# A change to a kernel

A Trainium2 kernel in raw Bass. Each change is traced through the code before it is run; then its result is given, and at the end why.

## The inputs

From the reference program:

~~~python
kernel_name = 'mk_xattn_ffn_d1_seqx_r8_46d9ff'
~~~

The reference program's inputs, by name, type and shape:

~~~text
x: float32 [64, 64, 128]
ctx_2048: float32 [64, 64, 256]
mask_BxS2_fk1: float32 [64, 64]
L0_xattn_W_src: float32 [256, 256]
L0_xattn_b_src: float32 [256]
L0_xattn_W_tgt: float32 [128, 128]
L0_xattn_b_tgt: float32 [128]
L0_xattn_W_out: float32 [128, 256]
L0_xattn_b_out: float32 [128]
L0_ffn_w_gate: float32 [352, 128]
L0_ffn_w_up: float32 [352, 128]
L0_ffn_w_down: float32 [128, 352]
~~~

## The kernel

This version passes the check below. Parts that the changes do not touch are left out, as marked.

~~~python
from contextlib import ExitStack
import concourse.bass as bass
from concourse import mybir
F32 = mybir.dt.float32
BF16 = mybir.dt.bfloat16
ALU = mybir.AluOpType
ACT = mybir.ActivationFunctionType
AX = mybir.AxisListType
P = 128
B, S, D = 64, 64, 128
C = 256
I = 352
H, HD = 8, 16
BLK = 16
TILES = 4
GT = TILES * P
NG = B * S // GT
NT = NG * TILES
PAIRS = H // 2
IP = 384
NB_X, NB_H = D // BLK, I // BLK
WP = 88
WR = I // WP
WBLK = 2 * WR * NB_X
WALL = WBLK + IP // BLK
UNITS = NT // 2
LAG = 7
EPS = 1e-5
BIG = 1e30
FLOOR = 1.0 + 2.0 ** -20
MAGIC = 2.0 ** 22
SIXTH_UP = (1.0 + 2.0 ** -22) / 6.0
TINY, TINY_UP = 1e-12, 1e-12 * (1.0 + 2.0 ** -22)
def on(g):
    return 0 <= g < NG
def evacuations():
    place = {}
    for m in range(NT + LAG + 1):
        if m % TILES == 1 and on(m // TILES + 1):
            place["x", m // TILES + 1] = len(place)
        if 0 <= m - LAG < NT:
            place["h", m - LAG] = len(place)
    return place
def xattn_ffn(nc, x, ctxT, mask_pairs, mask_rows, WsT, bkvq, WtT, WoT, bo, wg, wu, wd, out):
    with ExitStack() as ctx:
        def sb(name, shape, dt=F32):
            return ctx.enter_context(nc.sbuf_tensor(name, shape, dt))
        def sem(name):
            return ctx.enter_context(nc.semaphore(name))
# ... lines 50 to 63 left out
        wdT = sb("wdT", [P, 3, D])
        x_all = sb("x_all", [P, NT, D])
# ... lines 66 to 91 left out
        hh = [sb(f"hh{i}", [P, 2 * NB_H, BLK]) for i in range(2)]
        amh = [sb(f"amh{i}", [P, 2 * NB_H]) for i in range(2)]
        uph = sb("uph", [P, 2 * NB_H])
        ivh = [sb(f"ivh{i}", [P, 2 * NB_H]) for i in range(2)]
        sch = [sb(f"sch{i}", [P, 2 * NB_H]) for i in range(4)]
        wq_y, wq_a, wq_u = (sb(n, [P, WALL, BLK]) for n in ("wq_y", "wq_a", "wq_u"))
        yh, rh = ([w[:, i * 2 * NB_H:(i + 1) * 2 * NB_H, :] for i in range(2)] for w in (wq_y, wq_u))
        hq = [sb(f"hq{i}", [P, 2, IP]) for i in range(2)]
        hT = [sb(f"hT{i}", [P, 3, P]) for i in range(2)]
        sg = [mask_bc[:, 2 * GT + i * I:2 * GT + (i + 1) * I] for i in range(2)]
        uh = mask_bc[:, 2 * GT + 2 * I:2 * GT + 4 * I].rearrange("p (t i) -> p t i", t=2)
        y_out = [mask_bc[:, s * GT:(s + 1) * GT].rearrange("p (t d) -> p t d", t=TILES) for s in range(2)]
        wq_am, wq_nsc, wq_up, wq_iv = (sb(n, [P, WALL]) for n in ("wq_am", "wq_nsc", "wq_up", "wq_iv"))
        warm = sb("warm", [P, TILES])
        a_pair = ctx.enter_context(nc.psum_tensor("a_pair", [P, 2, 512], F32))
        bank = {i: ctx.enter_context(nc.psum_tensor(f"bank{i}", [P, 512], F32)) for i in (0, 1, 4, 5, 6, 7)}
        banks = [a_pair[:, i - 2, :] if i in (2, 3) else bank[i] for i in range(8)]
        s_bank, av_bank, o_bank, w0, w1 = banks[0:4], banks[4], banks[5], banks[6], banks[7]
        gu_bank, ah, d_bank, t_bank = (w0, w1, av_bank), a_pair[:, :, 0:I], o_bank, banks[0:2]
        last_av = banks[1]
        ld_x = [sem(f"ld_x{g}") for g in range(NG)]
        ld_c = [sem(f"ld_c{g}") for g in range(NG)]
        ld_m = [sem(f"ld_m{g}") for g in range(NG)]
        ld_ws, ld_wt, ld_b, ld_o, ld_fw, ld_mb = (sem(n) for n in ("ld_ws", "ld_wt", "ld_b", "ld_o", "ld_fw", "ld_mb"))
        out_d = [sem(f"out_d{s}") for s in range(2)]
        c_zero, c_id, c_sel, c_head, c_bk, mb_zero, v_zero, hq_zero, w_zero, nm_ok, bo_pe, bo_ok = (
            sem(n) for n in ("c_zero", "c_id", "c_sel", "c_head", "c_bk", "mb_zero", "v_zero", "hq_zero",
                             "w_zero", "nm_ok", "bo_pe", "bo_ok"))
        w_t, w_sb, wam_ok, wup_ok, wiv_ok, wy_ok, wa_ok, wu_ok, wr_ok, wq_ok = (
            sem(n) for n in ("w_t", "w_sb", "wam_ok", "wup_ok", "wiv_ok", "wy_ok", "wa_ok", "wu_ok", "wr_ok", "wq_ok"))
        stat1, aggr1, var1, nm1_ok, rstd1, nb1_ok, xn_ok, xb_ok = (
            sem(n) for n in ("stat1", "aggr1", "var1", "nm1_ok", "rstd1", "nb1_ok", "xn_ok", "xb_ok"))
        pe_xnT, pe_k, pe_q, pe_v, pe_s, pe_mm, pe_T, pe_av, pe_rd, pe_o = (
            sem(n) for n in ("pe_xnT", "pe_k", "pe_q", "pe_v", "pe_s", "pe_mm", "pe_T", "pe_av", "pe_rd", "pe_o"))
        xnT_ok, k_ok, qm_ok, v_ok, mx_ok, p_ok, sum_ok, rd_ok, rb_ok, pT_ok, av_ok, updT_ok, x2_ok = (
            sem(n) for n in ("xnT_ok", "k_ok", "qm_ok", "v_ok", "mx_ok", "p_ok", "sum_ok", "rd_ok", "rb_ok", "pT_ok",
                             "av_ok", "updT_ok", "x2_ok"))
        stat2, aggr2, var2, nm2_ok, rstd2, xn2_ok, am2_ok, sc2_ok, up2_ok, iv2_ok, y2_ok, a2_ok, u2_ok, r2_ok, xq_ok = (
            sem(n) for n in ("stat2", "aggr2", "var2", "nm2_ok", "rstd2", "xn2_ok", "am2_ok", "sc2_ok", "up2_ok",
                             "iv2_ok", "y2_ok", "a2_ok", "u2_ok", "r2_ok", "xq_ok"))
        pe_x0, x0_ok, pe_t, t_ok, pe_g, pe_u, pe_dn = (
            sem(n) for n in ("pe_x0", "x0_ok", "pe_t", "t_ok", "pe_g", "pe_u", "pe_dn"))
        sg_ok, h_ok, amh_ok, uph_ok, ivh_ok, sch_ok, yh_ok, ah_ok, uh_ok, rh_ok, hq_ok, yo_ok = (
            sem(n) for n in ("sg_ok", "h_ok", "amh_ok", "uph_ok", "ivh_ok", "sch_ok", "yh_ok", "ah_ok",
                             "uh_ok", "rh_ok", "hq_ok", "yo_ok"))
        x_tiles = x.rearrange("(n p) d -> p n d", p=P)
        out_tiles = out.rearrange("(n p) d -> p n d", p=P)
        cT_halves = ctxT.rearrange("(c p) t -> p c t", p=P)
        t_place = evacuations()
        def tiles(g):
            return slice(g * TILES, (g + 1) * TILES)
        def past(eng, semaphore, value):
            if value > 0:
                eng.wait_ge(semaphore, value)
        block = ctx.enter_context(nc.Block())
        @block.sync
        def _(sp):
            def load_x(g):
                sp.dma_start(x_all[:, tiles(g), :], x_tiles[:, tiles(g), :]).then_inc(ld_x[g], 16)
            def load_c(g):
                past(sp, pe_v, g - 3)
                sp.dma_start(cT[g % 4][:, :, :], cT_halves[:, :, g * GT:(g + 1) * GT]).then_inc(ld_c[g], 16)
            def load_m(g):
                t = slice(g * GT, (g + 1) * GT)
                sp.dma_start(mask_bc[:, t], mask_rows[:, t].to_broadcast([P, GT])).then_inc(ld_m[g], 16)
            def store(g):
                sp.wait_ge(yo_ok, g + 1)
                sp.dma_start(out_tiles[:, tiles(g), :], y_out[g % 2][:, :, :]).then_inc(out_d[g % 2], 16)
            load_x(0)
            load_c(0)
            load_x(1)
            load_m(0)
            sp.wait_ge(mb_zero, 1)
            for p in range(PAIRS):
                sp.dma_start(mask_b[32 * p:32 * p + 2, :, :].rearrange("b n s -> b (n s)"), mask_pairs).then_inc(ld_mb, 16)
            sp.wait_ge(w_zero, 2)
            for r, w in ((0, wg), (1, wu)):
                sp.dma_start(w_all[0:WP, r * WBLK // 2:(r + 1) * WBLK // 2, :].rearrange("p (r n) k -> p r (n k)", r=WR),
                             w.rearrange("(r p) k -> p r k", p=WP)).then_inc(ld_fw, 16)
            sp.dma_start(w_all[:, WBLK:WBLK + NB_H, :].rearrange("p n k -> p (n k)"), wd).then_inc(ld_fw, 16)
            load_c(1)
            load_x(2)
            sp.dma_start(woT[:, :, :], WoT.rearrange("(c p) o -> p c o", p=P)).then_inc(ld_o, 16)
            sp.dma_start(b_out[:, 0, :], bo.to_broadcast([P, D])).then_inc(ld_o, 16)
            load_m(1)
            load_x(3)
            load_c(2)
            load_m(2)
            for g in range(3, NG):
                if g + 1 < NG:
                    load_x(g + 1)
                load_m(g)
                load_c(g)
            for g in range(NG):
                store(g)
            for s in range(2):
                sp.wait_ge(out_d[s], 16 * (NG // 2))
        @block.gpsimd
        def _(pool):
            def rstd1_of(g):
                pool.wait_ge(aggr1, g + 1)
                nc.gpsimd.tensor_scalar(ve1[:, tiles(g)], mv1[:, tiles(g), 1], EPS, 1.0, ALU.add, ALU.mult).then_inc(var1, 1)
                nc.gpsimd.tensor_scalar(nm1[:, tiles(g)], mv1[:, tiles(g), 0], -1.0, 0.0, ALU.mult, ALU.add).then_inc(nm1_ok, 1)
                pool.wait_ge(var1, g + 1)
                nc.gpsimd.tensor_tensor(rs1[:, tiles(g)], ve1[:, tiles(g)], minus_half[:, :], ALU.pow).then_inc(rstd1, 1)
                pool.wait_ge(rstd1, g + 1)
                pool.wait_ge(nm1_ok, g + 1)
                nc.gpsimd.tensor_tensor(nb1[:, tiles(g)], nm1[:, tiles(g)], rs1[:, tiles(g)], ALU.mult).then_inc(nb1_ok, 1)
            def rstd2_of(g):
                pool.wait_ge(aggr2, g + 1)
                nc.gpsimd.tensor_scalar(ve2[:, tiles(g)], mv2[:, tiles(g), 1], EPS, 1.0, ALU.add, ALU.mult).then_inc(var2, 1)
                nc.gpsimd.tensor_scalar(nm2[:, tiles(g)], mv2[:, tiles(g), 0], -1.0, 0.0, ALU.mult, ALU.add).then_inc(nm2_ok, 1)
                pool.wait_ge(var2, g + 1)
                nc.gpsimd.tensor_tensor(rs2[:, tiles(g)], ve2[:, tiles(g)], minus_half[:, :], ALU.pow).then_inc(rstd2, 1)
            def xn2_of(g):
                pool.wait_ge(rstd2, g + 1)
                pool.wait_ge(nm2_ok, g + 1)
                pool.wait_ge(x2_ok, g + 1)
                past(pool, am2_ok, g)
                past(pool, y2_ok, g)
                for j in range(TILES):
                    n = g * TILES + j
                    last = nc.gpsimd.tensor_scalar(xn2[:, j * NB_X:(j + 1) * NB_X, :].rearrange("p n k -> p (n k)"),
                                                   x_all[:, n, :], nm2[:, n:n + 1], rs2[:, n:n + 1], ALU.add, ALU.mult)
                last.then_inc(xn2_ok, 1)
            def scales2_of(g):
                pool.wait_ge(am2_ok, g + 1)
                past(pool, iv2_ok, g)
                nc.gpsimd.tensor_scalar(up2[:, :], am2[:, :], SIXTH_UP, TINY_UP, ALU.mult, ALU.max).then_inc(up2_ok, 1)
                past(pool, xq_ok, g)
                nc.gpsimd.tensor_scalar(sc2[:, :], am2[:, :], -1.0 / 6.0, -TINY, ALU.mult, ALU.min).then_inc(sc2_ok, 1)
            def add_bias(g):
                pool.wait_ge(bo_ok, 1)
                pool.wait_ge(xn_ok, g + 1)
                xs = x_all[:, tiles(g), :]
                nc.gpsimd.tensor_tensor(xs, xs, b_out[:, :, :].to_broadcast([P, TILES, D]), ALU.add).then_inc(xb_ok, 1)
            def expand_reciprocals(g):
                pool.wait_ge(rd_ok, g + 1)
                past(pool, pe_rd, g)
                nc.gpsimd.tensor_copy(rden_bc[:, :, :].rearrange("r j (h d) -> r (j h) d", d=HD),
                                      rden[:, :, :, :].rearrange("r j p e -> r (j p e)").unsqueeze(2).to_broadcast(
                                          [P, TILES * H, HD])).then_inc(rb_ok, 1)
            def y_of(g):
                pool.wait_ge(iv2_ok, g + 1)
                past(pool, r2_ok, g)
                nc.gpsimd.tensor_tensor(y2[:, :, :], xn2[:, :, :],
                                        iv2[:, :].unsqueeze(2).to_broadcast([P, TILES * NB_X, BLK]),
                                        ALU.mult).then_inc(y2_ok, 1)
            def xq_of(g):
                pool.wait_ge(r2_ok, g + 1)
                pool.wait_ge(sc2_ok, g + 1)
                nc.gpsimd.tensor_tensor(xq_all[:, tiles(g), :].rearrange("p t (n k) -> p (t n) k", k=BLK),
                                        r2[:, :, :],
                                        sc2[:, :].unsqueeze(2).to_broadcast([P, TILES * NB_X, BLK]),
                                        ALU.mult).then_inc(xq_ok, 1)
            nc.gpsimd.memset(ident[:, :], 0.0).then_inc(c_zero, 1)
            nc.gpsimd.memset(neg_ident[:, :], 0.0).then_inc(c_zero, 1)
# ... lines 249 to 262 left out
            nc.gpsimd.tensor_scalar(neg_mask[:, tiles(0), :], mask_b[:, tiles(0), :], BIG, -BIG,
                                    ALU.mult, ALU.add).then_inc(nm_ok, 1)
            rstd1_of(1)
            nc.gpsimd.tensor_scalar(neg_mask[:, TILES:, :], mask_b[:, TILES:, :], BIG, -BIG,
                                    ALU.mult, ALU.add).then_inc(nm_ok, 1)
            for i in range(2):
                nc.gpsimd.memset(hq[i][:, :, I:IP], 0.0).then_inc(hq_zero, 1)
            rstd1_of(2)
            add_bias(0)
            def attn_step(k):
# ... lines 273 to 282 left out
                if k == 0:
                    pool.wait_ge(wiv_ok, 1)
                    nc.gpsimd.tensor_tensor(wq_y[:, :, :], w_all[:, :, :],
                                            wq_iv[:, :].unsqueeze(2).to_broadcast([P, WALL, BLK]),
                                            ALU.mult).then_inc(wy_ok, 1)
                if k == 3:
                    pool.wait_ge(wr_ok, 1)
                    nc.gpsimd.tensor_tensor(w_all[:, :, :], wq_u[:, :, :],
                                            wq_nsc[:, :].unsqueeze(2).to_broadcast([P, WALL, BLK]),
                                            ALU.mult).then_inc(wq_ok, 1)
                if on(g4):
                    y_of(g4)
# ... lines 295 to 302 left out
            def y_unit(u):
                i = u % 2
                pool.wait_ge(ivh_ok, u + 1)
                pool.wait_ge(h_ok, 2 * u + 2)
                past(pool, rh_ok, u - 1)
                nc.gpsimd.tensor_tensor(yh[i][:, :, :], hh[i][:, :, :],
                                        ivh[i][:, :].unsqueeze(2).to_broadcast([P, 2 * NB_H, BLK]),
                                        ALU.mult).then_inc(yh_ok, 1)
            def h_scales(u):
                pool.wait_ge(amh_ok, u + 1)
                past(pool, hq_ok, u - 3)
                nc.gpsimd.tensor_scalar(sch[u % 4][:, :], amh[u % 2][:, :], -1.0 / 6.0, -TINY,
                                        ALU.mult, ALU.min).then_inc(sch_ok, 1)
            def hq_unit(u):
                i = u % 2
                pool.wait_ge(rh_ok, u + 1)
                pool.wait_ge(sch_ok, u + 1)
                past(pool, pe_t, t_place["h", 2 * u - 3] + 1 if u >= 2 else 0)
                nc.gpsimd.tensor_tensor(hq[i][:, :, 0:I].rearrange("p t (n k) -> p t n k", k=BLK),
                                        rh[i][:, :, :].rearrange("p (t n) k -> p t n k", t=2),
                                        sch[u % 4][:, :].rearrange("p (t n) -> p t n", t=2).unsqueeze(3).to_broadcast(
                                            [P, 2, NB_H, BLK]),
                                        ALU.mult).then_inc(hq_ok, 1)
            for u in range(UNITS + 2):
                if 0 <= u - 2:
                    hq_unit(u - 2)
                if u == 5:
                    xq_of(NG - 2)
                if u < UNITS:
                    h_scales(u)
                    y_unit(u)
                if u == 0:
                    xq_of(NG - 3)
                if u == 1:
                    scales2_of(NG - 2)
                if u == 2:
                    y_of(NG - 2)
                if u == 5:
                    rstd2_of(NG - 1)
                if u == 6:
                    xn2_of(NG - 1)
                if u == 7:
                    scales2_of(NG - 1)
                if u == 8:
# ... lines 347 to 350 left out
        def _(act):
            def normalise1(g):
                act.wait_ge(nb1_ok, g + 1)
                act.wait_ge(ld_x[g], 16)
                past(act, pe_xnT, g - 1)
                for j in range(TILES):
                    n = g * TILES + j
                    last = nc.scalar.activation(xn[g % 2][:, j, :], x_all[:, n, :], ACT.Identity,
                                                bias=nb1[:, n:n + 1], scale=rs1[:, n:n + 1])
                last.then_inc(xn_ok, 1)
            def v_evac(g):
                s = g % 2
                act.wait_ge(pe_v, g + 1)
                past(act, pe_av, g - 1)
                act.wait_ge(v_zero, 2)
                vp = w0[:, :].rearrange("r (t p e d) -> r t p e d", t=TILES, p=PAIRS, e=2)
                for b in range(2):
                    for e in range(2):
                        last = nc.scalar.copy(val[s][64 * e:64 * e + 64, :, b, :, HD * e:HD * (e + 1)],
                                              vp[64 * b:64 * b + 64, :, :, e, :])
                last.then_inc(v_ok, 1)
            def av_evac(g):
                act.wait_ge(pe_av, g + 1)
                past(act, updT_ok, g)
                nc.scalar.copy(updU[:, :], (av_bank if g < NG - 1 else last_av)[:, :]).then_inc(av_ok, 1)
            def xnT_evac(g):
                act.wait_ge(pe_xnT, g + 1)
                past(act, pe_o, g - 2)
                nc.scalar.copy(xnT[g % 3][:, :], w0[:, :]).then_inc(xnT_ok, 1)
            def k_evac(g, e):
                act.wait_ge(pe_k, g + 1)
                past(act, pe_s, g - 1)
                act.wait_ge(c_bk, 1)
                evac = nc.scalar.activation(k_bd[g % 2][:, e, :], w1[:, :], ACT.Identity,
                                            bias=bk_of[:, e:e + 1], scale=head_of[:, e:e + 1])
                evac.then_inc(k_ok, 1)
            def exp(g, p):
                n = g * PAIRS + p
                act.wait_ge(pe_mm, n + 1)
                past(act, pe_T, n + 1 - 2 * PAIRS)
                past(act, sum_ok, n + 1 - 2 * PAIRS)
                nc.scalar.activation(prob[g % 2][p][:, :, :].rearrange("p j c -> p (j c)"), s_bank[p][:, :], ACT.Exp,
                                     scale=float(HD) ** -0.5).then_inc(p_ok, 1)
            def probT_evac(g, p):
                act.wait_ge(pe_T, g * PAIRS + p + 1)
                past(act, pe_av, g)
                nc.scalar.copy(probT[p][:, :, :].rearrange("p j c -> p (j c)"), s_bank[p][:, :]).then_inc(pT_ok, 1)
            def y2_abs(g):
                act.wait_ge(y2_ok, g + 1)
                past(act, r2_ok, g)
                nc.scalar.activation(a2[:, :, :], y2[:, :, :], ACT.Abs, scale=MAGIC).then_inc(a2_ok, 1)
            def weight_evac(c):
                act.wait_ge(w_t, c + 1)
                if c < 2:
                    nc.scalar.copy(guT[:, c, :], av_bank[:, 0:I]).then_inc(w_sb, 1)
                else:
                    nc.scalar.copy(wdT[:, :, :].rearrange("p c n -> p (c n)"), av_bank[:, 0:IP]).then_inc(w_sb, 1)
            def x0_evac():
                act.wait_ge(pe_x0, 1)
                nc.scalar.copy(xqT[0][:, :], w1[:, :]).then_inc(x0_ok, 1)
            def silu(n):
                act.wait_ge(pe_g, n + 1)
                past(act, h_ok, n - 1)
                nc.scalar.activation(sg[n % 2][:, :], gu_bank[2 * n % 3][:, 0:I], ACT.Silu).then_inc(sg_ok, 1)
            act.dma_start(wsT[:, :, :], WsT.rearrange("(c p) o -> p c o", p=P)).then_inc(ld_ws, 16)
            act.dma_start(b_kvq[:, :], bkvq).then_inc(ld_b, 16)
# ... lines 417 to 420 left out
            def attn_step(k):
# ... lines 422 to 454 left out
                if k == 1:
                    act.wait_ge(wy_ok, 1)
                    nc.scalar.activation(wq_a[:, :, :], wq_y[:, :, :], ACT.Abs, scale=MAGIC).then_inc(wa_ok, 1)
                if on(g4) and g4 < NG - 3:
                    y2_abs(g4)
            for k in range(NG + 1):
                attn_step(k)
            def h_abs(u):
                act.wait_ge(yh_ok, u + 1)
                past(act, rh_ok, u)
                nc.scalar.activation(ah, yh[u % 2][:, :, :].rearrange("p (t n) k -> p t (n k)", t=2), ACT.Abs,
                                     scale=MAGIC).then_inc(ah_ok, 1)
            def xqT_evac(g):
                place = t_place["x", g]
                act.wait_ge(pe_t, place + 1)
                past(act, pe_u, (g - 1) * TILES)
                nc.scalar.copy(xqT[g % 2][:, :], t_bank[place % 2][:, :]).then_inc(t_ok, 1)
            def hT_evac(n):
                place = t_place["h", n]
                act.wait_ge(pe_t, place + 1)
                past(act, pe_dn, n - 1)
                nc.scalar.copy(hT[n % 2][:, :, :].rearrange("p c t -> p (c t)"),
                               t_bank[place % 2][:, 0:IP]).then_inc(t_ok, 1)
            for m in range(NT + LAG + 1):
                if m < NT:
                    silu(m)
                if m == 0:
                    av_evac(NG - 1)
                if m % TILES == 1 and on(m // TILES + 1):
                    xqT_evac(m // TILES + 1)
                if m == 0:
                    y2_abs(NG - 3)
                if m == 8:
                    y2_abs(NG - 2)
                if m == 19:
                    y2_abs(NG - 1)
                if 0 <= m - LAG < NT:
                    hT_evac(m - LAG)
                if m % 2 and 0 <= (m - 3) // 2 < UNITS:
                    h_abs((m - 3) // 2)
        @block.vector
        def _(dve):
            nc.vector.memset(mask_b[:, :, :], 0.0).then_inc(mb_zero, 1)
            nc.vector.memset(w_all[64:P, 0:WBLK, :], 0.0).then_inc(w_zero, 1)
            nc.vector.memset(w_all[:, WBLK + NB_H:WALL, :], 0.0).then_inc(w_zero, 1)
            def stats(g, st, mv, st_ok, ag_ok):
                for j in range(TILES):
                    n = g * TILES + j
                    last = nc.vector.bn_stats(st[:, n, :], x_all[:, n, :])
                last.then_inc(st_ok, 1)
                dve.wait_ge(st_ok, g + 1)
                for j in range(TILES):
                    n = g * TILES + j
                    last = nc.vector.bn_aggr(mv[:, n, :], st[:, n, :])
                last.then_inc(ag_ok, 1)
            def stats1(g):
                dve.wait_ge(ld_x[g], 16)
                stats(g, st1, mv1, stat1, aggr1)
            def stats2(g):
                dve.wait_ge(x2_ok, g + 1)
                stats(g, st2, mv2, stat2, aggr2)
            def q_masked(g):
                dve.wait_ge(pe_q, g + 1)
                dve.wait_ge(ld_m[g], 16)
                if g == 0:
                    dve.wait_ge(ld_b, 16)
                past(dve, pe_s, g - 1)
                nc.vector.scalar_tensor_tensor(out=q_m[g % 2][:, :], in0=w0[:, :], scalar=b_q,
                                               in1=mask_bc[:, g * GT:(g + 1) * GT],
                                               op0=ALU.add, op1=ALU.mult).then_inc(qm_ok, 1)
            def row_max(g, p):
                n = g * PAIRS + p
                dve.wait_ge(pe_s, g + 1)
                past(dve, pe_mm, n + 1 - PAIRS)
                nc.vector.tensor_reduce(mx[p][:, :, :].rearrange("r j e -> r (j e)"),
                                        s_bank[p][:, :].rearrange("r (h s) -> r h s", s=S),
                                        AX.X, ALU.max).then_inc(mx_ok, 1)
            def row_sum(g, p):
                dve.wait_ge(p_ok, g * PAIRS + p + 1)
                past(dve, rd_ok, g)
                nc.vector.tensor_reduce(den[:, :, p, :], prob[g % 2][p][:, :, :].rearrange("r j (e s) -> r j e s", e=2),
                                        AX.X, ALU.add).then_inc(sum_ok, 1)
            def reciprocals(g):
                dve.wait_ge(sum_ok, (g + 1) * PAIRS)
                past(dve, rb_ok, g)
                nc.vector.reciprocal(rden[:, :, :, :], den[:, :, :, :]).then_inc(rd_ok, 1)
            def update(g):
                dve.wait_ge(av_ok, g + 1)
                dve.wait_ge(pe_rd, g + 1)
                past(dve, pe_o, g)
                nc.vector.tensor_tensor(updT[:, :], o_bank[:, :], updU[:, :], ALU.mult).then_inc(updT_ok, 1)
            def x2_add(g):
                dve.wait_ge(pe_o, g + 1)
                dve.wait_ge(xb_ok, g + 1)
                xs = x_all[:, tiles(g), :]
                nc.vector.tensor_tensor(xs, o_bank[:, :].rearrange("p (t d) -> p t d", t=TILES), xs, ALU.add).then_inc(x2_ok, 1)
            def block_max(g):
                dve.wait_ge(xn2_ok, g + 1)
                past(dve, up2_ok, g)
                past(dve, sc2_ok, g)
                nc.vector.tensor_reduce(am2[:, :], xn2[:, :, :], AX.X, ALU.max,
                                        apply_absolute_value=True).then_inc(am2_ok, 1)
            def block_reciprocal(g):
                dve.wait_ge(up2_ok, g + 1)
                past(dve, y2_ok, g)
                nc.vector.reciprocal(iv2[:, :], up2[:, :]).then_inc(iv2_ok, 1)
            def s3_round(g):
                dve.wait_ge(a2_ok, g + 1)
                dve.wait_ge(y2_ok, g + 1)
                nc.vector.scalar_tensor_tensor(out=u2[:, :, :], in0=a2[:, :, :], scalar=FLOOR * MAGIC, in1=y2[:, :, :],
                                               op0=ALU.max, op1=ALU.add).then_inc(u2_ok, 1)
                dve.wait_ge(u2_ok, g + 1)
                past(dve, xq_ok, g)
                nc.vector.scalar_tensor_tensor(out=r2[:, :, :], in0=a2[:, :, :], scalar=FLOOR * MAGIC, in1=u2[:, :, :],
                                               op0=ALU.max, op1=ALU.subtract).then_inc(r2_ok, 1)
            def weights_scales():
                dve.wait_ge(ld_fw, 16 * 3)
                dve.wait_ge(w_zero, 2)
                nc.vector.tensor_reduce(wq_am[:, :], w_all[:, :, :], AX.X, ALU.max,
                                        apply_absolute_value=True).then_inc(wam_ok, 1)
                dve.wait_ge(wam_ok, 1)
                nc.vector.tensor_scalar(wq_up[:, :], wq_am[:, :], SIXTH_UP, TINY_UP, ALU.mult, ALU.max).then_inc(wup_ok, 1)
                nc.vector.tensor_scalar(wq_nsc[:, :], wq_am[:, :], -1.0 / 6.0, -TINY, ALU.mult, ALU.min).then_inc(wam_ok, 1)
                dve.wait_ge(wup_ok, 1)
                nc.vector.reciprocal(wq_iv[:, :], wq_up[:, :]).then_inc(wiv_ok, 1)
            def weights_round():
                dve.wait_ge(wa_ok, 1)
                nc.vector.scalar_tensor_tensor(out=wq_u[:, :, :], in0=wq_a[:, :, :], scalar=FLOOR * MAGIC,
                                               in1=wq_y[:, :, :], op0=ALU.max, op1=ALU.add).then_inc(wu_ok, 1)
                dve.wait_ge(wu_ok, 1)
                nc.vector.scalar_tensor_tensor(out=wq_u[:, :, :], in0=wq_a[:, :, :], scalar=FLOOR * MAGIC,
                                               in1=wq_u[:, :, :], op0=ALU.max, op1=ALU.subtract).then_inc(wr_ok, 1)
            dve.wait_ge(c_id, 3)
            for p in range(1, PAIRS):
                nc.vector.tensor_copy(sel[32 * p:32 * p + 2, :, :], sel[0:2, :, :]).then_inc(c_sel, 1)
            nc.vector.tensor_reduce(head_of[:, :], ident[:, :].rearrange("r (q e d) -> r e q d", e=2, d=HD),
                                    AX.XY, ALU.add).then_inc(c_head, 1)
            stats1(0)
            dve.wait_ge(c_head, 1)
            dve.wait_ge(ld_b, 16)
            nc.vector.tensor_scalar(bk_of[:, :], head_of[:, :], b_k, None, ALU.mult).then_inc(c_bk, 1)
            stats1(1)
            def attn_step(k):
# ... lines 598 to 610 left out
                if k == 0:
                    dve.wait_ge(bo_pe, 1)
                    dve.wait_ge(ld_o, 32)
                    nc.vector.tensor_tensor(b_out[:, 0, :], o_bank[:, 0:D], b_out[:, 0, :], ALU.add).then_inc(bo_ok, 1)
                    weights_scales()
                    stats1(2)
# ... lines 617 to 637 left out
            def h_product(n):
                u, t = n // 2, n % 2
                dve.wait_ge(sg_ok, n + 1)
                dve.wait_ge(pe_u, n + 1)
                past(dve, yh_ok, u - 1)
                nc.vector.tensor_tensor(hh[u % 2][:, t * NB_H:(t + 1) * NB_H, :].rearrange("p n k -> p (n k)"),
                                        gu_bank[(2 * n + 1) % 3][:, 0:I], sg[n % 2][:, :], ALU.mult).then_inc(h_ok, 1)
            def h_max(u):
                dve.wait_ge(h_ok, 2 * u + 2)
                past(dve, sch_ok, u - 1)
                nc.vector.tensor_reduce(amh[u % 2][:, :], hh[u % 2][:, :, :], AX.X, ALU.max,
                                        apply_absolute_value=True).then_inc(amh_ok, 1)
            def h_reciprocal(u):
                dve.wait_ge(amh_ok, u + 1)
                past(dve, ivh_ok, u)
                nc.vector.tensor_scalar(uph[:, :], amh[u % 2][:, :], SIXTH_UP, TINY_UP, ALU.mult, ALU.max).then_inc(uph_ok, 1)
                dve.wait_ge(uph_ok, u + 1)
                past(dve, yh_ok, u - 1)
                nc.vector.reciprocal(ivh[u % 2][:, :], uph[:, :]).then_inc(ivh_ok, 1)
            def h_round(u):
                i = u % 2
                dve.wait_ge(ah_ok, u + 1)
                dve.wait_ge(yh_ok, u + 1)
                past(dve, rh_ok, u)
                nc.vector.scalar_tensor_tensor(out=uh, in0=ah, scalar=FLOOR * MAGIC,
                                               in1=yh[i][:, :, :].rearrange("p (t n) k -> p t (n k)", t=2),
                                               op0=ALU.max, op1=ALU.add).then_inc(uh_ok, 1)
                dve.wait_ge(uh_ok, u + 1)
                past(dve, hq_ok, u - 1)
                nc.vector.scalar_tensor_tensor(out=rh[i][:, :, :].rearrange("p (t n) k -> p t (n k)", t=2), in0=ah,
                                               scalar=FLOOR * MAGIC, in1=uh,
                                               op0=ALU.max, op1=ALU.subtract).then_inc(rh_ok, 1)
            def residual(g):
                dve.wait_ge(pe_dn, (g + 1) * TILES)
                past(dve, out_d[g % 2], 16 * (g // 2))
                nc.vector.tensor_tensor(y_out[g % 2][:, :, :], d_bank[:, :].rearrange("p (t d) -> p t d", t=TILES),
                                        x_all[:, tiles(g), :], ALU.add).then_inc(yo_ok, 1)
            for m in range(NT + LAG + 2):
                if m < NT:
                    h_product(m)
                if m < NT and (m - LAG) % TILES == 0 and on((m - LAG) // TILES - 1):
                    residual((m - LAG) // TILES - 1)
                if m == 0:
                    s3_round(NG - 3)
                if m % 2 == 0 and 0 <= m // 2 - 2 < UNITS:
                    h_round(m // 2 - 2)
                if m % 2 and m < NT:
                    h_max(m // 2)
                    h_reciprocal(m // 2)
                if m == 0:
                    update(NG - 1)
                if m == 3:
                    x2_add(NG - 1)
                if m == 4:
                    block_max(NG - 2)
                if m == 6:
                    block_reciprocal(NG - 2)
                if m == 9:
                    s3_round(NG - 2)
                if m == 11:
                    stats2(NG - 1)
                if m == 15:
                    block_max(NG - 1)
                if m == 17:
                    block_reciprocal(NG - 1)
                if m == 20:
                    s3_round(NG - 1)
                if m >= NT and (m - LAG) % TILES == 0 and on((m - LAG) // TILES - 1):
                    residual((m - LAG) // TILES - 1)
        @block.tensor
        def _(pe):
            def bias_of_values():
                pe.wait_ge(ld_o, 32)
                pe.wait_ge(ld_b, 16)
                nc.tensor.matmul(o_bank[:, 0:D], b_v.to_broadcast([P, P]), woT[:, 1, :],
                                 start=True, stop=True).then_inc(bo_pe, 1)
            def scores(g):
                s = g % 2
                pe.wait_ge(qm_ok, g + 1)
                pe.wait_ge(k_ok, 2 * g + 2)
                pe.wait_ge(nm_ok, 1 if g == 0 else 2)
                pe.wait_ge(c_sel, PAIRS - 1)
                past(pe, pT_ok, g * PAIRS)
                for p in range(PAIRS):
                    r = slice(32 * p, 32 * p + 2)
                    nc.tensor.matmul(s_bank[p][:, :], sel[r, :, :].rearrange("r b s -> r (b s)"),
                                     neg_mask[r, tiles(g), :].unsqueeze(2).to_broadcast([2, TILES, 2, S]),
# ... lines 725 to 734 left out
            def minus_max(g, p):
                pe.wait_ge(mx_ok, g * PAIRS + p + 1)
                nc.tensor.matmul(s_bank[p][:, :], neg_ident[:, :],
                                 mx[p][:, :, :].rearrange("r j e -> r (j e)").unsqueeze(2).to_broadcast([P, 2 * TILES, S]),
                                 start=False, stop=True, skip_group_check=True).then_inc(pe_mm, 1)
            def prob_transpose(g, p):
                pe.wait_ge(p_ok, g * PAIRS + p + 1)
                for j in range(TILES):
                    last = nc.tensor.transpose(s_bank[p][:, j * P:(j + 1) * P], prob[g % 2][p][:, j, :], ident[:, :])
                last.then_inc(pe_T, 1)
# ... lines 745 to 757 left out
            def spread_reciprocals(g):
                pe.wait_ge(rb_ok, g + 1)
                past(pe, x2_ok, g)
                pe.wait_ge(bo_ok, 1)
                for j in range(TILES):
                    last = nc.tensor.transpose(o_bank[:, j * P:(j + 1) * P], rden_bc[:, j, :], ident[:, :])
                last.then_inc(pe_rd, 1)
            def xn_transpose(g):
                pe.wait_ge(xn_ok, g + 1)
                past(pe, v_ok, g)
                for j in range(TILES):
                    last = nc.tensor.transpose(w0[:, j * P:(j + 1) * P], xn[g % 2][:, j, :], ident[:, :])
                last.then_inc(pe_xnT, 1)
            def k_project(g):
                pe.wait_ge(ld_ws, 16)
                pe.wait_ge(ld_c[g], 16)
                past(pe, k_ok, 2 * g)
                for c in range(2):
                    last = nc.tensor.matmul(w1[:, :], wsT[:, c, 0:D], cT[g % 4][:, c, :], start=(c == 0), stop=(c == 1))
                last.then_inc(pe_k, 1)
            def q_project(g):
                pe.wait_ge(ld_wt, 16)
                pe.wait_ge(xnT_ok, g + 1)
                nc.tensor.matmul(w0[:, :], wtT[:, :], xnT[g % 3][:, :], start=True, stop=True).then_inc(pe_q, 1)
            def v_project(g, half):
                pe.wait_ge(qm_ok, g + 1)
                for j in (2 * half, 2 * half + 1):
                    for c in range(2):
                        last = nc.tensor.matmul(w0[:, j * P:(j + 1) * P], cT[g % 4][:, c, j * P:(j + 1) * P],
                                                wsT[:, c, D:2 * D], start=(c == 0), stop=(c == 1))
                if half:
                    last.then_inc(pe_v, 1)
            def out_project(g):
                pe.wait_ge(updT_ok, g + 1)
                for j in range(TILES):
                    t = slice(j * P, (j + 1) * P)
                    nc.tensor.matmul(o_bank[:, t], xnT[g % 3][:, t], woT[:, 0, :], start=True, stop=False)
                    last = nc.tensor.matmul(o_bank[:, t], updT[:, t], woT[:, 1, :], start=False, stop=True)
                last.then_inc(pe_o, 1)
# ... lines 797 to 810 left out
            def x0_transpose():
                pe.wait_ge(xq_ok, 1)
                pe.wait_ge(k_ok, 2 * NG)
                for j in range(TILES):
                    last = nc.tensor.transpose(w1[:, j * P:(j + 1) * P], xq_all[:, j, :], ident[:, :])
                last.then_inc(pe_x0, 1)
            def xq_transpose(g):
                place = t_place["x", g]
                pe.wait_ge(xq_ok, g + 1)
                pe.wait_ge(pT_ok, NT)
                past(pe, t_ok, place - 1)
                for j in range(TILES):
                    last = nc.tensor.transpose(t_bank[place % 2][:, j * P:(j + 1) * P], xq_all[:, g * TILES + j, :], ident[:, :])
                last.then_inc(pe_t, 1)
            def gate_up(n):
                g, j = n // TILES, n % TILES
# ... lines 827 to 831 left out
                if n == 1:
                    pe.wait_ge(av_ok, NG - 1)
                if g > 0:
                    pe.wait_ge(t_ok, t_place["x", g] + 1)
                past(pe, h_ok, n - 1)
                nc.tensor.matmul(gu_bank[2 * n % 3][:, 0:I], xqT[g % 2][:, t], guT[:, 0, :],
                                 start=True, stop=True).then_inc(pe_g, 1)
                past(pe, sg_ok, n)
                nc.tensor.matmul(gu_bank[(2 * n + 1) % 3][:, 0:I], xqT[g % 2][:, t], guT[:, 1, :],
                                 start=True, stop=True).then_inc(pe_u, 1)
            def h_transpose(n):
                place, u = t_place["h", n], n // 2
                pe.wait_ge(hq_ok, u + 1)
                pe.wait_ge(hq_zero, 2)
                past(pe, t_ok, place - 1)
                for c in range(3):
                    last = nc.tensor.transpose(t_bank[place % 2][:, c * P:(c + 1) * P],
                                               hq[u % 2][:, n % 2, c * P:(c + 1) * P], ident[:, :])
                last.then_inc(pe_t, 1)
            def down(n):
                g, j = n // TILES, n % TILES
                pe.wait_ge(t_ok, t_place["h", n] + 1)
                if j == 0:
                    past(pe, yo_ok, g)
                    pe.wait_ge(x2_ok, NG)
                    pe.wait_ge(w_sb, 3)
                for c in range(3):
                    last = nc.tensor.matmul(d_bank[:, j * P:(j + 1) * P], hT[n % 2][:, c, :], wdT[:, c, :],
                                            start=(c == 0), stop=(c == 2))
                last.then_inc(pe_dn, 1)
            pe.wait_ge(c_id, 3)
            def attn_step(k):
                g1, g2, g3 = k, k - 1, k - 2
                if on(g2):
                    scores(g2)
                if on(g3):
                    attend(g3)
                    spread_reciprocals(g3)
                if k == 0:
                    k_project(0)
# ... lines 872 to 918 left out
def kernel(x, ctx_2048, mask_BxS2_fk1, L0_xattn_W_src, L0_xattn_b_src, L0_xattn_W_tgt, L0_xattn_b_tgt,
# ... lines 920 to 941 left out
    args = [nc.dram_tensor(f"in_{n}", a.shape, mybir.dt.from_np(a.dtype), kind="ExternalInput").ap()
            for n, a in arrays.items()]
    out = nc.dram_tensor("out_y", (B * S, D), F32, kind="ExternalOutput").ap()
# ... lines 945 to 948 left out
~~~

## The check

Each version is built for the chip and then run in the instruction-level simulator with its race detector on. The run must end, and the outputs must be finite and agree with the reference within bounds. A version can fail by a data race, a semaphore race, a deadlock, NaN or inf, wrong values, a read of memory that it has not written, or a refusal by the build. The simulator fills memory that was never written with NaN and refuses most reads of bytes that still belong to an earlier tile. The race detector takes semaphore waits and drains, with what follows from them, as order. Queue order serves between TensorE's matmuls and transposes, except in the row-tile case below; on another engine it does not order a compute instruction's write after an earlier compute instruction's read, whatever the distance. It also counts as data races, when nothing orders them, two engines on one PSUM bank and 32-partition quadrant, reads included; two matmuls from different row tiles of one tiling mode into one bank and quadrant; and two Pool instructions in which different Q7 cores both read or both write the same 16 partitions, the cores being counted from each operand's start partition. A wait on an engine's compute instruction covers its earlier compute instructions. Most reads of SBUF or PSUM bytes last written under another tensor's name are refused, padding included.

## Change 1, to the kernel above

~~~diff
--- before.py
+++ after.py
@@ -24,6 +24,8 @@
 WBLK = 2 * WR * NB_X
 WALL = WBLK + IP // BLK
 UNITS = NT // 2
+LAST_U = UNITS - 1
+D_BY_ACT = (NG - 3, NG - 2)
 LAG = 7
 EPS = 1e-5
 BIG = 1e30
@@ -109,6 +111,7 @@
         s_bank, av_bank, o_bank, w0, w1 = banks[0:4], banks[4], banks[5], banks[6], banks[7]
         gu_bank, ah, d_bank, t_bank = (w0, w1, av_bank), a_pair[:, :, 0:I], o_bank, banks[0:2]
         last_av = banks[1]
+        at_bank, last_d = (w1, av_bank), w0
         ld_x = [sem(f"ld_x{g}") for g in range(NG)]
         ld_c = [sem(f"ld_c{g}") for g in range(NG)]
         ld_m = [sem(f"ld_m{g}") for g in range(NG)]
@@ -131,9 +134,12 @@
                              "iv2_ok", "y2_ok", "a2_ok", "u2_ok", "r2_ok", "xq_ok"))
         pe_x0, x0_ok, pe_t, t_ok, pe_g, pe_u, pe_dn = (
             sem(n) for n in ("pe_x0", "x0_ok", "pe_t", "t_ok", "pe_g", "pe_u", "pe_dn"))
-        sg_ok, h_ok, amh_ok, uph_ok, ivh_ok, sch_ok, yh_ok, ah_ok, uh_ok, rh_ok, hq_ok, yo_ok = (
+        sg_ok, h_ok, amh_ok, uph_ok, ivh_ok, sch_ok, yh_ok, ah_ok, uh_ok, rh_ok, hq_ok, d_ok = (
             sem(n) for n in ("sg_ok", "h_ok", "amh_ok", "uph_ok", "ivh_ok", "sch_ok", "yh_ok", "ah_ok",
-                             "uh_ok", "rh_ok", "hq_ok", "yo_ok"))
+                             "uh_ok", "rh_ok", "hq_ok", "d_ok"))
+        yt_ok, at_ok, ut_ok, rt_ok = (sem(n) for n in ("yt_ok", "at_ok", "ut_ok", "rt_ok"))
+        hqt_ok = [sem(f"hqt_ok{t}") for t in range(2)]
+        yo_ok = [sem(f"yo_ok{g}") for g in range(NG)]
         x_tiles = x.rearrange("(n p) d -> p n d", p=P)
         out_tiles = out.rearrange("(n p) d -> p n d", p=P)
         cT_halves = ctxT.rearrange("(c p) t -> p c t", p=P)
@@ -155,8 +161,12 @@
                 t = slice(g * GT, (g + 1) * GT)
                 sp.dma_start(mask_bc[:, t], mask_rows[:, t].to_broadcast([P, GT])).then_inc(ld_m[g], 16)
             def store(g):
-                sp.wait_ge(yo_ok, g + 1)
+                sp.wait_ge(yo_ok[g], 1)
                 sp.dma_start(out_tiles[:, tiles(g), :], y_out[g % 2][:, :, :]).then_inc(out_d[g % 2], 16)
+            def store_last(part, t):
+                sp.wait_ge(yo_ok[NG - 1], part)
+                sp.dma_start(out_tiles[:, NT - TILES + t.start:NT - TILES + t.stop, :],
+                             y_out[1][:, t, :]).then_inc(out_d[1], 16)
             load_x(0)
             load_c(0)
             load_x(1)
@@ -182,10 +192,12 @@
                     load_x(g + 1)
                 load_m(g)
                 load_c(g)
-            for g in range(NG):
+            for g in range(NG - 1):
                 store(g)
-            for s in range(2):
-                sp.wait_ge(out_d[s], 16 * (NG // 2))
+            store_last(1, slice(0, TILES - 1))
+            store_last(2, slice(TILES - 1, TILES))
+            sp.wait_ge(out_d[0], 16 * (NG // 2))
+            sp.wait_ge(out_d[1], 16 * (NG // 2 + 1))
         @block.gpsimd
         def _(pool):
             def rstd1_of(g):
@@ -323,14 +335,40 @@
                                         sch[u % 4][:, :].rearrange("p (t n) -> p t n", t=2).unsqueeze(3).to_broadcast(
                                             [P, 2, NB_H, BLK]),
                                         ALU.mult).then_inc(hq_ok, 1)
+            def y_tile(t):
+                pool.wait_ge(ivh_ok, UNITS)
+                pool.wait_ge(h_ok, NT)
+                pool.wait_ge(rh_ok, LAST_U - 1)
+                b = slice(t * NB_H, (t + 1) * NB_H)
+                nc.gpsimd.tensor_tensor(yh[1][:, b, :], hh[1][:, b, :],
+                                        ivh[1][:, b].unsqueeze(2).to_broadcast([P, NB_H, BLK]), ALU.mult).then_inc(yt_ok, 1)
+            def hq_first_tile():
+                pool.wait_ge(rt_ok, 1)
+                pool.wait_ge(sch_ok, UNITS)
+                pool.wait_ge(pe_t, t_place["h", NT - 5] + 1)
+                nc.gpsimd.tensor_tensor(hq[1][:, 0, 0:I].rearrange("p (n k) -> p n k", k=BLK), rh[1][:, 0:NB_H, :],
+                                        sch[LAST_U % 4][:, 0:NB_H].unsqueeze(2).to_broadcast([P, NB_H, BLK]),
+                                        ALU.mult).then_inc(hqt_ok[0], 1)
+            def residual_sum(g):
+                pool.wait_ge(d_ok, D_BY_ACT.index(g) + 1)
+                ys = y_out[g % 2][:, :, :]
+                nc.gpsimd.tensor_tensor(ys, ys, x_all[:, tiles(g), :], ALU.add).then_inc(yo_ok[g], 1)
             for u in range(UNITS + 2):
-                if 0 <= u - 2:
+                if 0 <= u - 2 < LAST_U:
                     hq_unit(u - 2)
                 if u == 5:
                     xq_of(NG - 2)
                 if u < UNITS:
                     h_scales(u)
+                if u < LAST_U:
                     y_unit(u)
+                if u == LAST_U:
+                    y_tile(0)
+                    y_tile(1)
+                if u == UNITS + 1:
+                    hq_first_tile()
+                    residual_sum(D_BY_ACT[0])
+                    residual_sum(D_BY_ACT[1])
                 if u == 0:
                     xq_of(NG - 3)
                 if u == 1:
@@ -475,7 +513,18 @@
                 past(act, pe_dn, n - 1)
                 nc.scalar.copy(hT[n % 2][:, :, :].rearrange("p c t -> p (c t)"),
                                t_bank[place % 2][:, 0:IP]).then_inc(t_ok, 1)
+            def abs_tile(t):
+                act.wait_ge(yt_ok, t + 1)
+                act.wait_ge(h_ok, NT)
+                nc.scalar.activation(at_bank[t][:, 0:I], yh[1][:, t * NB_H:(t + 1) * NB_H, :].rearrange("p n k -> p (n k)"),
+                                     ACT.Abs, scale=MAGIC).then_inc(at_ok, 1)
+            def down_evac(g):
+                act.wait_ge(pe_dn, (g + 1) * TILES)
+                past(act, out_d[g % 2], 16 * (g // 2))
+                nc.scalar.copy(y_out[g % 2][:, :, :].rearrange("p t d -> p (t d)"), d_bank[:, :]).then_inc(d_ok, 1)
             for m in range(NT + LAG + 1):
+                if m >= NT and (m - LAG - 1) % TILES == 0 and (m - LAG - 1) // TILES - 1 in D_BY_ACT:
+                    down_evac((m - LAG - 1) // TILES - 1)
                 if m < NT:
                     silu(m)
                 if m == 0:
@@ -490,8 +539,11 @@
                     y2_abs(NG - 1)
                 if 0 <= m - LAG < NT:
                     hT_evac(m - LAG)
-                if m % 2 and 0 <= (m - 3) // 2 < UNITS:
+                if m % 2 and 0 <= (m - 3) // 2 < LAST_U:
                     h_abs((m - 3) // 2)
+                if m == 2 * LAST_U + 3:
+                    abs_tile(0)
+                    abs_tile(1)
         @block.vector
         def _(dve):
             nc.vector.memset(mask_b[:, :, :], 0.0).then_inc(mb_zero, 1)
@@ -671,16 +723,47 @@
                 dve.wait_ge(pe_dn, (g + 1) * TILES)
                 past(dve, out_d[g % 2], 16 * (g // 2))
                 nc.vector.tensor_tensor(y_out[g % 2][:, :, :], d_bank[:, :].rearrange("p (t d) -> p t d", t=TILES),
-                                        x_all[:, tiles(g), :], ALU.add).then_inc(yo_ok, 1)
+                                        x_all[:, tiles(g), :], ALU.add).then_inc(yo_ok[g], 1)
+            def residual_last(t):
+                dve.wait_ge(pe_dn, NT - TILES + t.stop)
+                dve.wait_ge(out_d[1], 16 * (NG // 2 - 1))
+                nc.vector.tensor_tensor(y_out[1][:, t, :],
+                                        last_d[:, t.start * D:t.stop * D].rearrange("p (t d) -> p t d", d=D),
+                                        x_all[:, NT - TILES + t.start:NT - TILES + t.stop, :],
+                                        ALU.add).then_inc(yo_ok[NG - 1], 1)
+            def round_tile(t):
+                b = slice(t * NB_H, (t + 1) * NB_H)
+                dve.wait_ge(at_ok, t + 1)
+                dve.wait_ge(yt_ok, t + 1)
+                dve.wait_ge(rh_ok, LAST_U)
+                nc.vector.scalar_tensor_tensor(out=uh[:, t, :], in0=at_bank[t][:, 0:I], scalar=FLOOR * MAGIC,
+                                               in1=yh[1][:, b, :].rearrange("p n k -> p (n k)"),
+                                               op0=ALU.max, op1=ALU.add).then_inc(ut_ok, 1)
+                dve.wait_ge(ut_ok, t + 1)
+                dve.wait_ge(hq_ok, LAST_U - 1)
+                nc.vector.scalar_tensor_tensor(out=rh[1][:, b, :].rearrange("p n k -> p (n k)"), in0=at_bank[t][:, 0:I],
+                                               scalar=FLOOR * MAGIC, in1=uh[:, t, :],
+                                               op0=ALU.max, op1=ALU.subtract).then_inc(rt_ok, 1)
+            def hq_last_tile():
+                dve.wait_ge(rt_ok, 2)
+                dve.wait_ge(sch_ok, UNITS)
+                dve.wait_ge(pe_t, t_place["h", NT - 5] + 1)
+                nc.vector.tensor_tensor(hq[1][:, 1, 0:I].rearrange("p (n k) -> p n k", k=BLK), rh[1][:, NB_H:, :],
+                                        sch[LAST_U % 4][:, NB_H:].unsqueeze(2).to_broadcast([P, NB_H, BLK]),
+                                        ALU.mult).then_inc(hqt_ok[1], 1)
             for m in range(NT + LAG + 2):
                 if m < NT:
                     h_product(m)
-                if m < NT and (m - LAG) % TILES == 0 and on((m - LAG) // TILES - 1):
+                if (m - LAG) % TILES == 0 and 0 <= (m - LAG) // TILES - 1 < D_BY_ACT[0]:
                     residual((m - LAG) // TILES - 1)
                 if m == 0:
                     s3_round(NG - 3)
-                if m % 2 == 0 and 0 <= m // 2 - 2 < UNITS:
+                if m % 2 == 0 and 0 <= m // 2 - 2 < LAST_U:
                     h_round(m // 2 - 2)
+                if m == 2 * LAST_U + 4:
+                    round_tile(0)
+                    round_tile(1)
+                    hq_last_tile()
                 if m % 2 and m < NT:
                     h_max(m // 2)
                     h_reciprocal(m // 2)
@@ -702,8 +785,8 @@
                     block_reciprocal(NG - 1)
                 if m == 20:
                     s3_round(NG - 1)
-                if m >= NT and (m - LAG) % TILES == 0 and on((m - LAG) // TILES - 1):
-                    residual((m - LAG) // TILES - 1)
+            residual_last(slice(0, TILES - 1))
+            residual_last(slice(TILES - 1, TILES))
         @block.tensor
         def _(pe):
             def bias_of_values():
@@ -841,7 +924,10 @@
                                  start=True, stop=True).then_inc(pe_u, 1)
             def h_transpose(n):
                 place, u = t_place["h", n], n // 2
-                pe.wait_ge(hq_ok, u + 1)
+                if u < LAST_U:
+                    pe.wait_ge(hq_ok, u + 1)
+                else:
+                    pe.wait_ge(hqt_ok[n % 2], 1)
                 pe.wait_ge(hq_zero, 2)
                 past(pe, t_ok, place - 1)
                 for c in range(3):
@@ -851,12 +937,18 @@
             def down(n):
                 g, j = n // TILES, n % TILES
                 pe.wait_ge(t_ok, t_place["h", n] + 1)
+                bank = d_bank if g < NG - 1 else last_d
                 if j == 0:
-                    past(pe, yo_ok, g)
+                    if g == NG - 1:
+                        pe.wait_ge(h_ok, NT)
+                    elif g - 1 in D_BY_ACT:
+                        pe.wait_ge(d_ok, 1)
+                    elif g > 0:
+                        pe.wait_ge(yo_ok[g - 1], 1)
                     pe.wait_ge(x2_ok, NG)
                     pe.wait_ge(w_sb, 3)
                 for c in range(3):
-                    last = nc.tensor.matmul(d_bank[:, j * P:(j + 1) * P], hT[n % 2][:, c, :], wdT[:, c, :],
+                    last = nc.tensor.matmul(bank[:, j * P:(j + 1) * P], hT[n % 2][:, c, :], wdT[:, c, :],
                                             start=(c == 0), stop=(c == 2))
                 last.then_inc(pe_dn, 1)
             pe.wait_ge(c_id, 3)
~~~

### Trace

1. Hunks in order, with NG = 8, NT = 32, UNITS = 16, LAG = 7.
- Constants: `LAST_U` = 15, `D_BY_ACT` = (5, 6).
- Banks: `at_bank` = (w1, av_bank), banks 7 and 4; `last_d` = w0, bank 6.
- Semaphores: `d_ok`, `yt_ok`, `at_ok`, `ut_ok`, `rt_ok`, two `hqt_ok`, eight `yo_ok[g]`.
- SP: `store` for g = 0..6, `store_last` in two parts from `y_out[1]`, final waits 64 and 80.
- Pool: `y_tile`, `hq_first_tile`, `residual_sum`; unit 15 leaves `y_unit` and `hq_unit`.
- ACT: `abs_tile` into `at_bank`, `down_evac` from `d_bank` into `y_out`; unit 15 leaves `h_abs`.
- DVE: `residual` for g < 5, `residual_last`, `round_tile`, `hq_last_tile`.
- PE: `h_transpose` waits on `hqt_ok`; `down` picks its bank and waits.

The bodies of `attn_step`, part of `gate_up` and PE's final loop are left out, so PE's order of `down` and `h_transpose` is not printed.

2. Store counts. `out_d[0]` gets g = 0, 2, 4, 6: 64. `out_d[1]` gets g = 1, 3, 5 and two parts: 80. Both final waits match. Each full store waits on a `y_out` write that waited for the earlier store on that semaphore, so those never overlap. The two `store_last` DMAs may overlap, and only their full total of 80 is awaited. About 13 semaphores are added to roughly 110; the Trainium skill, "Trainium Kernel Development and Optimization", gives 256 per core.

3. `t_place`. x entries fall at m = 1, 5, ..., 25 (x1..x7) and h n at m = n + 7. From n = 18 on all seven x entries precede, so place = n + 7: h24 = 31, h25 = 32, h27 = 34, h28 = 35, h29 = 36, h31 = 38.

4. ACT's tail. `down_evac` needs m >= 32 and (m − 8) % 4 == 0: m = 32 gives g = 5, m = 36 gives g = 6. The queue runs: m = 32 `down_evac(5)`, `hT_evac(25)`; m = 33 `hT_evac(26)`, `abs_tile(0)`, `abs_tile(1)`; m = 34 `hT_evac(27)`; m = 35 `hT_evac(28)`; m = 36 `down_evac(6)`, `hT_evac(29)`; then 30 and 31. `down_evac(5)` waits `pe_dn` >= 24 and `out_d[1]` >= 32 (stores 1 and 3). `down_evac(6)` waits `pe_dn` >= 28 and `out_d[0]` >= 48 (stores 0, 2, 4). Both `y_out` slots are free before the copy.

5. `d_bank` reuse. `down(4)`..`down(20)` wait `yo_ok[0..4]`, raised by DVE's `residual` at m = 11, 15, ..., 27. `down(24)` has g − 1 = 5 in `D_BY_ACT` and waits `d_ok` >= 1, which is `down_evac(5)`. Is a fixed 1 too little for group 7? `down(28)` takes the `g == NG - 1` branch and writes `last_d`, so `d_bank` is never rewritten after `down_evac(6)`. That read follows `pe_dn` >= 28.

6. Deadlock? `down_evac(5)` needs `down(23)`, which needs `hT_evac(23)` from m = 30, earlier on ACT. In the passing code `hT_evac(25)` at the same m already waits `pe_dn` >= 24, so the printed wait adds no new demand on PE order; likewise `hT_evac(29)` waits `pe_dn` >= 28 at m = 36. Pool's order: u = 15 `hq_unit(13)`, `h_scales(15)`, both `y_tile`; u = 16 `hq_unit(14)`; u = 17 `hq_first_tile`, `residual_sum(5)`, `residual_sum(6)`. `abs_tile` needs `y_tile`, which needs `ivh_ok` 16 from DVE m = 31. `round_tile` at DVE m = 34 follows `h_round(14)` at m = 32. `residual_last` waits `out_d[1]` >= 48, store 5, released by `residual_sum(5)`, which needs only `hq_first_tile` and `d_ok` 1. No cycle shows in these lines.

7. `y_tile` writes halves of `yh[1]`. Earlier readers are `h_abs(13)` and `h_round(13)`; `pool.wait_ge(rh_ok, LAST_U - 1)` = 14 covers both, since the round waited `ah_ok`. Inputs are covered by `ivh_ok` 16 and `h_ok` 32.

8. `abs_tile` banks. Gate n uses `gu_bank[2n % 3]`, up n uses `gu_bank[(2n+1) % 3]`. n = 30: w0, w1. n = 31: av_bank, w0. The last DVE reader of w1 is `h_product(30)`; av_bank's last reader is `silu(31)`, which `h_product(31)` waited for through `sg_ok` 32. `act.wait_ge(h_ok, NT)` orders all of them. `round_tile(0)` reads bank 7 while `abs_tile(1)` may write bank 4: different banks. The PSUM writes are fp32 and each DVE instruction has one PSUM input.

9. `round_tile`. `uh` was last read by `h_round(14)`, closed by `dve.wait_ge(rh_ok, LAST_U)` = 15. `rh[1]` was last read by `hq_unit(13)`, closed by `hq_ok` >= 14. Both counters reach 15.

10. Writes to `hq[1]`. The removed `hq_unit(15)` waited `t_place["h", 2 * u - 3] + 1` with u = 15, which is h27. The new `NT - 5` is 27: 35, the same value. `hq[1]` for unit 13 is read by transposes 26 and 27, both covered. Pool writes `[:, 0, 0:I]`, DVE writes `[:, 1, 0:I]`, disjoint; `h_transpose(30)` and `(31)` each wait on their own `hqt_ok`. `sch[3]` follows `sch_ok` 16.

11. `residual_sum(g)` reads `x_all` from Pool. Order after `x2_add`: `d_ok` follows `pe_dn`, and `down` waited `x2_ok` >= 8. Both operands are SBUF and start at partition 0. Each `yo_ok[g]` has a single incrementer.

12. `last_d`. `down(28)` writes w0 after `h_ok` 32, which closes `h_product(31)`'s read. Now the split read. `residual_last(slice(0, 3))` has `dve.wait_ge(pe_dn, NT - TILES + t.stop)` = 31, raised by `down(30)`, and reads `last_d[:, 0:384]` on all 128 partitions. `down(31)` has j = 3 and only `pe.wait_ge(t_ok, t_place["h", n] + 1)` = 39; it writes `bank[:, 384:512]` of the same w0. Is either ordered after the other? `t_ok` 39 is `hT_evac(31)`, which waits `pe_t` 39 and `pe_dn` >= 30. `pe_t` 39 follows `hqt_ok[1]` from `hq_last_tile`, which precedes `residual_last` on DVE and says nothing of it. The DVE read's other wait, `out_d[1]` >= 48, descends from `down_evac(5)` and `hq_first_tile`, all before `down(31)`. `yo_ok[7]` is awaited only by SP. The Trainium skill, "PSUM — Partial Sum Buffer", states that a TensorE write and a VectorE read in one bank and quadrant collide even at disjoint columns. These two accesses share bank 6 in all four quadrants with no order between them.

13. `residual_last(slice(3, 4))` waits `pe_dn` >= 32 and reads columns 384:512, ordered after all matmuls. `yo_ok[7]` counts 1 then 2 from DVE, matching `store_last`.

14. Weighing. Counts, slot reuse and operand legality close on printed lines, and no deadlock appears. One pair remains: DVE's first `residual_last` read of w0 against the matmuls of `down(31)` into w0, unordered on every schedule because no printed wait links them. The forecast is a PSUM bank conflict reported as a data race near the end of the run.

Verdict before the run: it fails with a data race (chance of passing: 6 in 100).

### Result

The version failed with a data race.

~~~text
PsumBankConflict: PSUM bank conflict (core 0): DVE READ(bank6) and the earlier PE WRITE(bank6) both use PSUM bank 6, partitions 0-31, and nothing orders them: the earlier instruction is PE instruction #1220 and engine DVE is only synchronized with PE instructions through #1217.
Prior Instruction I-4052 :  PE Matmult out=[dt.float32@bank6_set+384:[[512, 128], [1, 128]]] in=[dt.float32@wdT_set+256:[[384, 128], [1, 128]], dt.float32@hT1_set+256:[[384, 128], [1, 128]]] start_tensor_calc=False stop_tensor_calc=True tile_size=(128, 128) tile_position=(0, 0)  update:S[pe_dn]++1
Current Instruction I-2321 : DVE TensorTensor wait:S[out_d1]>=48 out=[dt.float32@mask_bc_set+512:[[4096, 128], [1, 384]]] in=[dt.float32@bank6_set:[[512, 128], [1, 384]], dt.float32@x_all_set+3584:[[4096, 128], [1, 384]]] op=AluOpType.add  update:S[yo_ok7]++1
~~~

## Trying a fix

Step 12 found it: PE #1220 is the last matmul of `down(31)`, writing bank6 columns 384:512; DVE's `[1, 384]` read, synchronized through #1217, ends at `down(30)`. Giving `down(31)` bank 7, already freed through `hq_last_tile`, separates them without delaying that matmul, unlike a wait on `yo_ok[7]`.

~~~diff
--- before.py
+++ after.py
@@ -112,5 +112,5 @@
         gu_bank, ah, d_bank, t_bank = (w0, w1, av_bank), a_pair[:, :, 0:I], o_bank, banks[0:2]
         last_av = banks[1]
-        at_bank, last_d = (w1, av_bank), w0
+        at_bank, last_d = (w1, av_bank), (w0, w1)
         ld_x = [sem(f"ld_x{g}") for g in range(NG)]
         ld_c = [sem(f"ld_c{g}") for g in range(NG)]
@@ -729,5 +729,6 @@
                 dve.wait_ge(out_d[1], 16 * (NG // 2 - 1))
                 nc.vector.tensor_tensor(y_out[1][:, t, :],
-                                        last_d[:, t.start * D:t.stop * D].rearrange("p (t d) -> p t d", d=D),
+                                        last_d[t.start // (TILES - 1)][:, t.start * D:t.stop * D].rearrange(
+                                            "p (t d) -> p t d", d=D),
                                         x_all[:, NT - TILES + t.start:NT - TILES + t.stop, :],
                                         ALU.add).then_inc(yo_ok[NG - 1], 1)
@@ -938,5 +939,5 @@
                 g, j = n // TILES, n % TILES
                 pe.wait_ge(t_ok, t_place["h", n] + 1)
-                bank = d_bank if g < NG - 1 else last_d
+                bank = d_bank if g < NG - 1 else last_d[j // (TILES - 1)]
                 if j == 0:
                     if g == NG - 1:
~~~

Tiles 28 to 30 stay in w0 and tile 31 goes to w1, on both the PE and the DVE side. The new risk is w1's earlier use by `abs_tile(0)` and `round_tile(0)`: `hq_last_tile` waits `rt_ok` 2, and `hqt_ok[1]`, `pe_t` and `t_ok` 39 carry that order to `down(31)`. The second residual waits `pe_dn` 32. A fault hidden so late in the run is the remaining doubt, a small one. Chance of passing: 90 in 100.

The patched version passed the check.

The run confirms that the fault is gone in the simulator; the patched version was not run on a chip. The patch cures it: `down(31)` writes `last_d[1]`, which is `w1`, and the second `residual_last` reads it there. The patch adds no wait and keeps the split read and store. The forecast's trust in the order through `hqt_ok[1]` held.

## Why change 1 failed

The deciding rule comes from the message and the Trainium skill, "PSUM — Partial Sum Buffer": two engines on one bank and quadrant collide even at disjoint columns. In the passing kernel `residual` waited `pe_dn` at `(g + 1) * TILES`, after the group's last matmul, and each later group's first `down` waited `yo_ok`.

A chip would be harmed whenever the two accesses overlap in time: the same page reports error 1004 and mostly wrong data for colliding readers (not run here).

The trace in hindsight. Step 12 decided it. Step 2 miscounted the semaphores: the change adds 15 and drops the single `yo_ok`, a net 14 on the 119 in the printed declarations, and 133 is still under 256. Steps 6 and 12 rested partly on PE's final loop, which is left out. The message settles that no wait there orders the pair. The patched version, which differs only in `last_d` and its uses, settles the deadlock doubt of step 6 for the simulator.

To carry over. When a PSUM evacuation is split so that part of a bank is read early, check whether TensorE still writes other columns of that bank and quadrant; the remaining matmuls need another bank or quadrant, or a wait on either side, or what follows from waits and drains, must order them and the read, and a borrowed bank needs its last reader ordered before the write, by a new wait or by waits already there.
